# A change to a kernel

A Trainium2 kernel in raw Bass. Each change is traced through the code before it is run; then its result is given, and at the end why.

## The inputs

From the reference program:

~~~python
kernel_name = 'mk_conv_preact_d2_conv_nchw1024_r4_456f6f'
~~~

The reference program's inputs, by name, type and shape:

~~~text
x: float32 [16, 256, 32, 32]
L0_conv_W1: float32 [8, 16, 256]
L0_conv_b1: float32 [8, 16]
L0_conv_W2: float32 [8, 256, 16]
L0_conv_b2: float32 [8, 256]
L0_conv_Wg: float32 [8, 256]
L0_conv_bg: float32 [8]
L1_conv_in_proj_w: float32 [768, 256]
L1_conv_in_proj_b: float32 [768]
L1_conv_dw_w: float32 [256, 1, 3]
L1_conv_dw_b: float32 [256]
L1_conv_dbc_w: float32 [34, 256]
L1_conv_dbc_b: float32 [34]
L1_conv_A_log: float32 [2, 8]
L1_conv_Dparam: float32 [2]
L1_conv_mobius: float32 [2, 4]
L1_conv_out_proj_w: float32 [256, 256]
L1_conv_out_proj_b: float32 [256]
~~~

## The kernel

This version passes the check below. Parts that the changes do not touch are left out, as marked.

~~~python
import numpy as np
from contextlib import ExitStack
import concourse.bass as bass
from concourse import mybir
F32 = mybir.dt.float32
U32 = mybir.dt.uint32
ALU = mybir.AluOpType
ACT = mybir.ActivationFunctionType
AX = mybir.AxisListType
P = 128
B, C, IMG = 16, 256, 32
N = IMG * IMG
CT = C // P
H, S = 2, 8
E, R = 8, 16
NB = 2
PH = B // NB
NT = N // P
L = 16
CPT = P // L
NC = N // L
K1 = 1 + 2 * S
ROW = NB * (P + K1)
XROW = NB * (P + S + 1)
CROW = NB * (1 + S)
Q = NB * NT
HALF = 512
EPS = 1e-5
SEG, CUM = 0, Q * L
EEW = CUM + Q
ARG, BETWEEN, CTURN = EEW, EEW + 2 * Q, EEW + 3 * Q
D_CHUNK, D_UPTO, D_BLOCK, D_W = 0, NT, 2 * NT, 3 * NT
CONST_WIDTHS = dict(ident=P, after=P, upto=P, ones=P, fromstart=L, chunk=CPT, causal=P // 2, diag=L, gridcol=2 * NT,
                    block=P, behind=P, earlier=CPT, again=H * Q, own=NT, carry=P,
                    before=P, group=P)
SETUP_ONLY = ("before", "group")
CONST_AT = {}
# ... lines 38 to 41 left out
SETUP_W = sum(CONST_WIDTHS[_name] for _name in SETUP_ONLY)
CONST_W = _at - SETUP_W
PRM_P, PRM_S, PRM_B, PRM_BIAS, PRM_W = 0, 2, 4, 6, 12
GROUPS = ((0, 2 * NB), (2 * NB, B - 2 * NB))
# ... lines 46 to 65 left out
def build(nc, x_d, w1g_d, b1g_d, w2_d, b2_d, inw_d, inb_d, dww_d, dwb_d, dbcw_d, dbcb_d, alog_d,
          alogt_d, dpar_d, mob_d, outw_d, outb_d, const_d, out_d):
    with ExitStack() as ctx:
        def sb(name, width, dt=F32):
            return ctx.enter_context(nc.sbuf_tensor(name, [P, width], dt))
        def sem(name):
            return ctx.enter_context(nc.semaphore(name))
        def v(tensor, off, *dims, parts=P, p0=0):
            width = tensor.shape[1]
            assert off + sum(step * (count - 1) for step, count in dims) < width
            return bass.AP(tensor, p0 * width + off, [[width, parts]] + [list(d) for d in dims])
        xt_d = nc.dram_tensor("xt_scratch", [H * N, ROW], F32)
        yt_d = nc.dram_tensor("yt_scratch", [H * N, NB * P], F32)
        cd_d = nc.dram_tensor("cd_scratch", [H * N, S * NB], F32)
        HK = H * K1
        XB = 3
# ... lines 82 to 112 left out
        W_OFF = S * EEW
        HQ = H * Q
        DO, DN, UPTO = (k * HQ for k in (10, 11, 12))
        U = CT * B
        W1G, B1G, W2, B2 = 0, 272, 408, 664
        BN, A_SUM, A_SQ, MEAN, SQ, T, SQR = 2048, 2432, 2448, 2464, 2496, 2528, 2560
        VAR, MG, TMP, SC, RSTD, A_, B_, HID = 2688, 2720, 2752, 2784, 2816, 2848, 2880, 2912
        GROUP_AT = 3200
        STAGED = (xb[0], xb[1], xb[2], gt, big, xp, gt, big)
        BY_ACT = 4
        TIES, LATER, BASE, RANK = 16, 32, 48, 64
        ROW_TILES = 4
        INB, DWW, DWB, OUTB, DBCB, ANEG, DPAR, MOB, ANEGT = 0, 6, 12, 14, 16, 50, 66, 68, 84
        pj = [ctx.enter_context(nc.psum_tensor(f"pj{i}", [P, HALF], F32)) for i in range(4)]
        tp = [ctx.enter_context(nc.psum_tensor(f"tp{i}", [P, HALF], F32)) for i in range(2)]
        sg = ctx.enter_context(nc.psum_tensor("sg", [P, HALF], F32))
        st = ctx.enter_context(nc.psum_tensor("st", [P, HALF], F32))
        def const(name, *dims, off=0, parts=P):
            width = CONST_WIDTHS[name]
            table, at = (rseg, 0) if name == "before" else (cst, CONST_AT[name] - P)
            if name == "ident":
                table, at = dw, HK
            return v(table, at + off, *(dims or ((1, width),)), parts=parts)
# ... lines 136 to 138 left out
        out_stored = [[sem(f"out_stored{par}{b}") for b in range(NB)] for par in range(XB)]
        rows_scattered = sem("rows_scattered")
        x_rows_in = [sem(f"x_rows_in{h}") for h in range(H)]
        dbc_rows_in = sem("dbc_rows_in")
# ... lines 143 to 145 left out
        y_gathered = [sem(f"y_gathered{h}") for h in range(H)]
        staged_in = [[sem(f"staged_in{i}{b}") for b in range(NB)] for i in range(XB, PH)]
        proj_in = sem("proj_in")
        scores_ready = sem("scores_ready")
# ... lines 150 to 157 left out
        pool_set = sem("pool_set")
        mob_v = sem("mob_v")
        chain_v = sem("chain_v")
        chain_p = sem("chain_p")
        chain_a = sem("chain_a")
        stats_done = sem("stats_done")
        stats_done_a = sem("stats_done_a")
        setup_v = sem("setup_v")
        setup_a = sem("setup_a")
        params_ready = sem("params_ready")
        ranks_ready = sem("ranks_ready")
        pcur_ready = sem("pcur_ready")
        x_scaled = sem("x_scaled")
        a_full, a_drained = sem("a_full"), sem("a_drained")
        g_full, g_drained = sem("g_full"), sem("g_drained")
        e_full, e_drained = sem("e_full"), sem("e_drained")
        o_full, o_drained = sem("o_full"), sem("o_drained")
        r_drained = sem("r_drained")
        x_full, x_drained = sem("x_full"), sem("x_drained")
        r_full = sem("r_full")
        c_full = sem("c_full")
        y_full, y_drained = sem("y_full"), sem("y_drained")
        stage_ready = sem("stage_ready")
        conv_step = [sem(f"conv_step{ct}") for ct in range(CT)]
        xf_ready = sem("xf_ready")
        sp_v = sem("sp_v")
        sp_a = sem("sp_a")
        r_ready = sem("r_ready")
        sg_full = sem("sg_full")
        ee_ready = sem("ee_ready")
        w_ready = sem("w_ready")
        bc_step = sem("bc_step")
        bblk_ready = sem("bblk_ready")
        cblk_ready = sem("cblk_ready")
        m_step = sem("m_step")
        mblk_ready = sem("mblk_ready")
        st_full = sem("st_full")
        scan_step = sem("scan_step")
        carry_ready = sem("carry_ready")
        carry_full = sem("carry_full")
        states_ready = sem("states_ready")
        g_ready = sem("g_ready")
        z_ready = sem("z_ready")
        out_ready = sem("out_ready")
        pool_passed = sem("pool_passed")
        A_U, R_U, G_U, E_U, O_U = NB * 4, H * NB * 2, NB * 4, NB * 4, NB * 4
        X_U, Y_U = NB * NT, NB * H * 2
        BIAS_TILES = NT // 2
        BIAS_U = 1 + NT // BIAS_TILES
        def wait(eng, semaphore, value):
            if isinstance(value, int) and value <= 0:
                return
            eng.wait_ge(semaphore, value)
        def first(i):
            return isinstance(i, int) and i == 0
        def last_phase(i):
            return isinstance(i, int) and i == PH - 1
        def ends_next(i):
            return isinstance(i, int) and i >= PH - 2
        def residual_at(i):
            return stage if last_phase(i) else rs
        def x_loads(i):
            return 16 * (1 + i // XB)
        def x_landed(i, b):
            return x_in[i][b] if i < XB else staged_in[i - XB][b]
        def staged(i, b, ct, off=0, n=N):
            return v(STAGED[i], (b * CT + ct) * N + off, (1, n))
        def comparison(h, j, off, n):
            if j < ROW_TILES:
                tensor, at = ((crow, 2 * N), (mblk, 0))[h]
                at += sum(N - k * P for k in range(j)) // 2
                off -= j * P
            else:
                tensor, at = (bblk, cblk)[h], (j - ROW_TILES) * (N - ROW_TILES * P) // 2
                off -= ROW_TILES * P
            return v(tensor, at + off // 2, (1, n // 2)).bitcast(mybir.dt.bfloat16)
        def x_view(par, b, ct, off=0, n=N):
            return v(xb[par], (b * CT + ct) * N + off, (1, n))
        x_dram = x_d.rearrange("b (t p) n -> p b t n", p=P)
        out_dram = out_d.rearrange("b (t p) n -> p b t n", p=P)
        block = ctx.enter_context(nc.Block())
        @block.sync
        def _(sp):
            def load_x(i, par, b):
                at = i * NB + b
                sp.dma_start(v(xb[par], b * CT * N, (CT * N, 1), (N, CT), (1, N)), x_dram[:, at:at + 1]).then_inc(x_in[par][b], 16)
            def load_for_statistics(i):
                for b in range(NB):
                    if i < XB:
                        load_x(i, i, b)
                    else:
                        at = i * NB + b
                        sp.dma_start(v(STAGED[i], b * CT * N, (N, CT), (1, N)), x_dram[:, at]).then_inc(staged_in[i - XB][b], 16)
            sp.dma_start(v(small, MOB, (1, 8)), bass.AP(mob_d.tensor, 0, [[0, P], [1, 8]])).then_inc(grid_in, 16)
            sp.dma_start(cst[:, :], const_d[:, P:CONST_W]).then_inc(grid_in, 16)
            sp.dma_start(v(dw, HK, (1, P)), const_d[:, 0:P]).then_inc(grid_in, 16)
            load_for_statistics(0)
            load_for_statistics(1)
            sp.dma_start(v(inw, 0, (3 * C, CT), (1, 3 * C)), inw_d).then_inc(proj_in, 16)
            for ct in range(CT):
                sp.dma_start(v(dw, (1 - ct) * (HK + P), (1, HK)), dbcw_d[:, ct]).then_inc(proj_in, 16)
            load_for_statistics(2)
            load_for_statistics(3)
            sp.dma_start(v(outw, 0, (C, CT), (1, C)), outw_d).then_inc(proj_in, 16)
            load_for_statistics(4)
            load_for_statistics(5)
            for i in (6, 7):
                sp.wait_ge(stats_done, i - 2)
                sp.wait_ge(stats_done_a, min(i - 2, BY_ACT) * NB)
                load_for_statistics(i)
            def store_c(i):
                sp.wait_ge(rows_scattered, 256 * (i + 1))
                sp.dma_start(bass.AP(cd_d, 0, [[S * NB, P], [P * S * NB, H * NT], [1, S * NB]]),
                             bass.AP(xt_d, NB * (P + 1 + S), [[ROW, P], [P * ROW, H * NT], [1, S * NB]])).then_inc(c_stored, 16)
            def load_rows(i):
                if first(i):
                    sp.wait_ge(stats_done, 6)
                else:
                    sp.wait_ge(r_full, 2 * H * i)
                sp.dma_start(v(cn, 0, (CROW, H * NT), (1, CROW)),
                             bass.AP(xt_d, NB * (P + S), [[ROW, P], [P * ROW, H * NT], [1, CROW]])).then_inc(dbc_rows_in, 16)
                def by_places(h, off, width):
                    return (v(xp, h * NT * XROW + off, (XROW, NT), (1, width)),
                            bass.AP(xt_d, h * N * ROW + off, [[NT * ROW, P], [ROW, NT], [1, width]]))
                for h in range(H):
                    sp.dma_start(*by_places(h, NB * P, NB * (S + 1))).then_inc(dbc_rows_in, 16)
                for h in range(H):
                    sp.dma_start(*by_places(h, 0, NB * P)).then_inc(x_rows_in[h], 16)
            def load_c(i):
                sp.wait_ge(c_stored, 16 * (i + 1))
                if not first(i):
                    sp.wait_ge(y_full, i * Y_U)
                run = NT * L * S * NB
                for h in range(H):
                    sp.dma_start(v(crow, h * run, (1, run)), bass.AP(cd_d, h * CPT * run, [[run, CPT], [0, L], [1, run]])).then_inc(crow_in[h], 16)
            def store_y(i, h):
                sp.wait_ge(r_drained, i * R_U + (h + 1) * 4)
                for b, p0, parts, to in ((0, 0, P, 0), (1, 0, P // 2, P // 2), (1, P // 2, P // 2, 0)):
                    sp.dma_start(bass.AP(yt_d, (h * N + to * NT) * NB * P + b * P, [[NT * NB * P, parts], [NB * P, NT], [1, P]]),
                                 v(rs, h * NT * NB * P + b * P, (NB * P, NT), (1, P), parts=parts, p0=p0)).then_inc(y_stored[h], 16)
            def store_out(i, b):
                sp.wait_ge(out_ready, (i * NB + b + 1) * CT)
                at = i * NB + b
                sp.dma_start(out_dram[:, at:at + 1], v(xb[i % XB], b * CT * N, (CT * N, 1), (N, CT), (1, N))).then_inc(out_stored[i % XB][b], 16)
            def cycle(i):
                if 0 < i < PH - 2:
                    for b in range(NB):
                        sp.wait_ge(out_stored[(i - 1) % XB][b], 16 * ((i - 1) // XB + 1))
                        load_x(i + 2, (i + 2) % XB, b)
                for h in range(H):
                    store_y(i, h)
                if i < PH - 1:
                    store_c(i + 1)
                    load_rows(i + 1)
                    load_c(i + 1)
                for b in range(NB):
                    store_out(i, b)
            store_c(0)
            load_rows(0)
            load_c(0)
            for i in range(PH):
                cycle(i)
            for i in range(PH - XB, PH):
                for b in range(NB):
                    sp.wait_ge(out_stored[i % XB][b], 16 * (i // XB + 1))
        @block.gpsimd
        def _(pool):
            def hold(semaphore, value):
                if isinstance(value, int) and value <= 0:
                    return
                pool.wait_ge(semaphore, value)
                pool.sem_inc(pool_passed, 1)
            def scale_x(i, images=range(NB)):
                if i < NB:
                    hold(scales_ready, 1)
                else:
                    hold(pcur_ready, i + 1)
                par = i % XB
                for b in images:
                    hold(x_in[par][b], x_loads(i))
                    params = v(pcur, (par * NB + b) * PRM_W, (1, PRM_W))
                    for ct in range(CT):
                        last = nc.gpsimd.tensor_scalar(x_view(par, b, ct), x_view(par, b, ct),
                                                       params[:, PRM_P + ct:PRM_P + ct + 1],
                                                       params[:, PRM_B + ct:PRM_B + ct + 1], ALU.mult, ALU.add)
                    last.then_inc(x_scaled, 1)
            def scatter(i):
                for nt in range(NT):
                    if nt % BIAS_TILES == 0:
                        hold(stage_ready, i * BIAS_U + 2 + nt // BIAS_TILES)
                    if nt == 0:
                        hold(dbc_rows_in, 16 * (1 + H) * i)
                        for h in range(H):
                            hold(x_rows_in[h], 16 * i)
                        hold(c_stored, 16 * i)
                    for h in range(H):
                        k = h * NT + nt
                        pool.indirect_dma_start(
                            out=xt_d.ap(), out_offset=bass.IndirectOffsetOnAxis(ap=idx[:, k:k + 1], axis=0),
                            in_=v(stage, (nt * H + h) * ROW, (1, ROW)), in_offset=None).then_inc(rows_scattered, 16)
            def scattered(i):
                hold(rows_scattered, 256 * (i + 1))
            def gather(i, h):
                hold(y_stored[h], 48 * (i + 1))
                if h == 0:
                    hold(w_ready, H * (i + 1))
                for nt in range(NT):
                    k = h * NT + nt
                    pool.indirect_dma_start(
                        out=v(crow, k * NB * P, (1, NB * P)), out_offset=None, in_=yt_d.ap()[0:(h + 1) * N],
                        in_offset=bass.IndirectOffsetOnAxis(ap=idx[:, k:k + 1], axis=0)).then_inc(y_gathered[h], 16)
                if h == H - 1:
                    hold(y_gathered[0], 128 * (i + 1))
                    hold(y_gathered[1], 128 * (i + 1))
            def cycle(i):
                if 0 < i < PH - 2:
                    scale_x(i + 2, (0,))
                if i < PH - 1:
                    scatter(i + 1)
                if i < PH - 2:
                    scale_x(i + 2, (1,) if i else range(NB))
                if i < PH - 1:
                    scattered(i + 1)
                for h in range(H):
                    gather(i, h)
            def spread(h):
                nc.gpsimd.tensor_tensor(v(mblk, h * N, (P, NT), (1, P)), v(bc8, 7 * H * NT + h * NT, (1, NT), (0, P)),
                                        const("ident", (0, NT), (1, P)), ALU.mult).then_inc(diag_ready, 1)
            def compare(h, j):
                mine = v(m16, h * NT + j, (1, 1))
                lo, hi = ROW_TILES * P, j * P + P
                def row(a, b):
                    return v(crow, h * N + a, (1, b - a))
                last = nc.gpsimd.tensor_scalar(comparison(h, j, lo, hi - lo), row(lo, hi), mine, None, ALU.is_gt)
                if j < NT - 1:
                    nc.gpsimd.tensor_scalar(comparison(h, j, hi, N - hi), row(hi, N), mine, None, ALU.is_ge)
                else:
                    last.then_inc(compared, 1)
            nc.gpsimd.memset(onesb[:, :], 1.0)
            for h in range(H):
                for j in range(NT):
                    nc.gpsimd.memset(v(m16, BASE + h * NT + j, (1, 1)), float(h * N + (N - j * P if j < ROW_TILES else 0)))
            nc.gpsimd.memset(v(m16, LATER, (1, H * NT)), 0.0)
            nc.gpsimd.memset(v(rs, BN, (1, CT * B * 12)), 0.0).then_inc(pool_set, 1)
            hold(grid_in, 3 * 16)
            hold(scores_ready, 1)
            for h in range(H):
                spread(h)
            scale_x(0, (1,))
            hold(score_rows_out, 1)
            for h in range(H):
                for j in range(ROW_TILES, NT):
                    compare(h, j)
                scale_x(1, (h,))
            hold(ranks_ready, 1)
            scatter(0)
            scattered(0)
            for i in range(PH):
                cycle(i)
        @block.scalar
        def _(act):
            def bcast(src, n):
                return bass.AP(src.tensor, 0, [[0, P], [1, n]])
            act.dma_start(v(rseg, 0, (1, P)), const_d[:, CONST_W:CONST_W + P]).then_inc(weights_in, 16)
            act.dma_start(v(rs, GROUP_AT, (1, P)), const_d[:, CONST_W + P:CONST_W + 2 * P]).then_inc(weights_in, 16)
            act.dma_start(v(rs, W1G, (136, CT), (1, 136)), w1g_d).then_inc(weights_in, 16)
            act.dma_start(v(rs, B1G, (1, 136), parts=1), b1g_d).then_inc(weights_in, 16)
            act.dma_start(v(rs, W2, (1, C)), w2_d).then_inc(weights_in, 16)
            act.dma_start(v(rs, B2, (1, C), parts=E), b2_d).then_inc(weights_in, 16)
            act.dma_start(v(small, ANEG, (1, 16)), bcast(alog_d, 16)).then_inc(weights_in, 16)
            act.dma_start(v(small, ANEGT, (1, H)), alogt_d).then_inc(weights_in, 16)
            act.dma_start(v(small, INB, (1, 6)), inb_d).then_inc(weights_in, 16)
            act.wait_ge(mob_v, 1)
            nc.scalar.activation(v(small, MOB + 10, (1, 2)), v(small, MOB + 8, (1, 2)), ACT.Sqrt).then_inc(setup_a, 1)
            nc.scalar.preload_act_table_set("natural_log_exp_and_others")
            def statistics(i, b):
                image = i * NB + b
                spare = v(xf[b], 0, (1, N)), v(xf[b], N, (1, N))
                wait(act, stats_done_a, image - 1)
                act.wait_ge(x_landed(i, b), 16)
                src = staged(i, b, 1)
                nc.scalar.activation(spare[0], src, ACT.Identity, accum_out=v(rs, A_SUM + image, (1, 1)))
                nc.scalar.activation(spare[1], src, ACT.Square, accum_out=v(rs, A_SQ + image, (1, 1))).then_inc(stats_done_a, 1)
            def deviation(g, given):
                lo, n = GROUPS[g]
                variance = v(rs, VAR + lo, (B, CT), (1, n))
                nc.scalar.preload_act_table_set("sqrt_and_others")
                act.wait_ge(chain_v, g * V_CHAIN + given)
                nc.scalar.activation(variance, variance, ACT.Sqrt).then_inc(chain_a, 1)
            def softmax(g):
                n = GROUPS[g][1]
                act.wait_ge(chain_v, g * V_CHAIN + V_MAX)
                nc.scalar.activation(v(rs, HID, (1, E), parts=n), v(rs, HID, (1, E), parts=n), ACT.Exp,
                                     bias=v(rs, HID + 140, (1, 1), parts=n), accum_out=v(rs, HID + 141, (1, 1), parts=n)).then_inc(chain_a, 1)
            def sigmoid(g):
                lo, n = GROUPS[g]
                act.wait_ge(chain_p, g * P_CHAIN + P_EXPERT)
                nc.scalar.activation(v(rs, SC + lo, (B, CT), (1, n)), v(pj[3] if g else st, 0, (n, CT), (1, n)), ACT.Exp,
                                     scale=-1.0).then_inc(chain_a, 1)
            for i in range(2):
                for b in range(NB):
                    statistics(i, b)
            act.wait_ge(weights_in, 9 * 16)
            nc.scalar.activation(v(small, ANEG, (1, 16)), v(small, ANEG, (1, 16)), ACT.Exp).then_inc(setup_a, 1)
            nc.scalar.activation(v(small, ANEGT, (1, H)), v(small, ANEGT, (1, H)), ACT.Exp).then_inc(setup_a, 1)
            act.dma_start(v(small, DPAR, (1, 2)), bcast(dpar_d, 2)).then_inc(proj_in, 16)
            act.dma_start(v(small, DBCB, (1, H * K1)), bcast(dbcb_d, H * K1)).then_inc(proj_in, 16)
            act.dma_start(v(small, DWW, (1, 6)), dww_d).then_inc(proj_in, 16)
            act.dma_start(v(small, DWB, (1, 2)), dwb_d).then_inc(proj_in, 16)
            act.dma_start(v(small, OUTB, (1, 2)), outb_d).then_inc(proj_in, 16)
            act.wait_ge(score_rows, 1)
            for k in range(4):
                nc.scalar.copy(v(crow, k * HALF, (1, HALF)), pj[k][:, :])
            nc.scalar.copy(v(m16, 0, (1, H * NT)), v(sg, 0, (1, H * NT))).then_inc(score_rows_out, 1)
            deviation(0, V_VAR)
            nc.scalar.preload_act_table_set("natural_log_exp_and_others")
            softmax(0)
            statistics(2, 0)
            sigmoid(0)
            statistics(2, 1)
            deviation(0, V_VAR2)
            act.wait_ge(scales_ready, 1)
            nc.scalar.activation(x_view(0, 0, 1), x_view(0, 0, 1), ACT.Identity, bias=v(pcur, PRM_B + 1, (1, 1)),
                                 scale=v(pcur, PRM_P + 1, (1, 1))).then_inc(x_first, 1)
            statistics(3, 0)
            nc.scalar.preload_act_table_set("silu_and_others")
            act.wait_ge(proj_in, 9 * 16)
            def bias(par, b, ot):
                return v(pcur, (par * NB + b) * PRM_W + PRM_BIAS + ot, (1, 1))
            def project(i, par, b, ot):
                act.wait_ge(pcur_ready, i + 1)
                if b or not first(i):
                    act.wait_ge(conv_step[ot], (i * NB + b) * 3)
                for nt in range(2):
                    k = b * 4 + ot * 2 + nt
                    act.wait_ge(a_full, i * A_U + k + 1)
                    nc.scalar.activation(v(xs, ot * (N + 2) + 1 + nt * HALF, (1, HALF)), pj[k % 4][:, :], ACT.Silu,
                                         bias=bias(par, b, ot)).then_inc(a_drained, 1)
            def first_tap(i, b, ot):
                act.wait_ge(a_drained, i * A_U + b * 4 + ot * 2 + 2)
                wait(act, x_full, (i - 1) * X_U + (b + 1) * NT)
                nc.scalar.activation(v(xf[b], ot * N, (1, N)), v(xs, ot * (N + 2), (1, N)), ACT.Copy,
                                     scale=v(small, DWW + ot * 3, (1, 1))).then_inc(conv_step[ot], 1)
            def convolved(i, b):
                for ot in range(CT):
                    act.wait_ge(conv_step[ot], (i * NB + b + 1) * 3)
                    nc.scalar.activation(v(xf[b], ot * N, (1, N)), v(xf[b], ot * N, (1, N)), ACT.Silu,
                                         bias=v(small, DWB + ot, (1, 1))).then_inc(xf_ready, 1)
            def softplus(i):
                if not first(i):
                    nc.scalar.preload_act_table_set("natural_log_exp_and_others")
                act.wait_ge(sp_v, i * 10 + 1)
                nc.scalar.activation(v(dts, 64, (1, 64)), v(dts, 0, (1, 64)), ACT.Exp, scale=-1.0).then_inc(sp_a, 1)
                act.wait_ge(sp_v, i * 10 + 2)
                nc.scalar.activation(v(dts, 192, (1, 64)), v(dts, 128, (1, 64)), ACT.Ln).then_inc(sp_a, 1)
            def decays(i, h):
                act.wait_ge(sg_full, i * H + h + 1)
                wait(act, w_ready, i * H + h)
                wait(act, states_ready, (i * H + h - 1) * NT)
                if first(i) and h == 0:
                    act.wait_ge(stats_done, PH)
                for b in range(NB):
                    half = dict(parts=P // NB, p0=b * (P // NB))
                    nc.scalar.activation(v(dcy, h * D_W, (1, D_W), **half), v(sg, ARG + b * NT, (Q, 3), (1, NT), **half), ACT.Exp,
                                         scale=v(small, ANEGT + h, (1, 1), **half))
                for s in range(S):
                    last = nc.scalar.activation(v(big, s * EEW, (1, EEW)), v(sg, 0, (1, EEW)), ACT.Exp,
                                                scale=v(small, ANEG + h * S + s, (1, 1)))
                last.then_inc(ee_ready, 1)
            def rows_out(i, b, tiles=range(NT)):
                if b == 0 and tiles[0] == 0:
                    wait(act, rows_scattered, 256 * i)
                for nt in tiles:
                    act.wait_ge(x_full, i * X_U + b * NT + nt + 1)
                    o = nt * H * ROW
                    nc.scalar.copy(v(stage, o + b * P, (ROW, H), (1, P)), v(tp[nt % 2], 0, (P + HK, H), (1, P)))
                    nc.scalar.copy(v(stage, o + NB * P + b, (ROW, H), (NB, K1)),
                                   v(tp[nt % 2], P, (K1, H), (1, K1))).then_inc(x_drained, 1)
            def result(i, h, half):
                if h == 0 and half == 0:
                    wait(act, out_ready, i * NB * CT)
                if first(i) and h == 1 and half == 0:
                    act.wait_ge(params_ready, 1)
                act.wait_ge(r_full, (i * H + h) * 2 + half + 1)
                for b in range(NB):
                    nc.scalar.copy(v(rs, (h * NT + half * 4) * NB * P + b * P, (NB * P, 4), (1, P)),
                                   v(pj[2 * half + b], 0, (P, 4), (1, P))).then_inc(r_drained, 1)
            def gate(i, par, units):
                for k in units:
                    b, ct, nt = k // 4, k // 2 % 2, k % 2
                    if k == 0:
                        wait(act, o_full, i * O_U)
                        if first(i):
                            act.wait_ge(stats_done, 7)
                            act.wait_ge(pcur_ready, 2)
                    act.wait_ge(g_full, i * G_U + k + 1)
                    nc.scalar.activation(v(gt, (b * CT + ct) * N + nt * HALF, (1, HALF)), pj[k % 4][:, :], ACT.Silu,
                                         bias=bias(par, b, 4 + ct)).then_inc(g_drained, 1)
            def gate_again(i, b, ct):
                act.wait_ge(g_drained, i * G_U + b * 4 + ct * 2 + 2)
                g = v(gt, (b * CT + ct) * N, (1, N))
                nc.scalar.activation(g, g, ACT.Silu).then_inc(g_ready, 1)
            def residual(i, par, units=range(E_U)):
                if not last_phase(i):
                    for h in range(H):
                        act.wait_ge(y_stored[h], 48 * (i + 1))
                elif units[0] == 0:
                    act.wait_ge(rows_scattered, 256 * PH)
                for k in units:
                    ct, b, nt = k // 4, k // 2 % 2, k % 2
                    act.wait_ge(e_full, i * E_U + k + 1)
                    nc.scalar.activation(v(residual_at(i), (b * CT + ct) * N + nt * HALF, (1, HALF)), pj[k % 4][:, :], ACT.Silu,
                                         bias=bias(par, b, 2 + ct)).then_inc(e_drained, 1)
            def output(i, units):
                for k in units:
                    b, ot, nt = k // 4, k // 2 % 2, k % 2
                    if k % 4 == 0:
                        act.wait_ge(z_ready, i * 4 + 3 + b)
                    act.wait_ge(o_full, i * O_U + k + 1)
                    nc.scalar.activation(v(rs, (b * CT + ot) * N + nt * HALF, (1, HALF)), pj[k % 4][:, :], ACT.Silu,
                                         bias=v(small, OUTB + ot, (1, 1))).then_inc(o_drained, 1)
            def cycle(i):
                par = i % XB
                more, beyond = i < PH - 1, i < PH - 2
                if more:
                    rows_out(i + 1, 1)
# ... lines 584 to 645 left out
            convolved(1, 1)
            for i in range(PH):
                cycle(i)
        @block.vector
        def _(dve):
            n = [0]
            def link(ins):
                n[0] += 1
                ins.then_inc(setup_v, 1)
                dve.wait_ge(setup_v, n[0])
            def signal(ins, semaphore, number):
                ins.then_inc(semaphore, 1)
                dve.wait_ge(semaphore, number)
# ... lines 659 to 697 left out
            def count_rows(h, tiles):
                dve.wait_ge(score_rows_out, 1)
                for j in tiles:
                    last = nc.vector.tensor_scalar(comparison(h, j, j * P, N - j * P), v(crow, h * N + j * P, (1, N - j * P)), v(m16, h * NT + j, (1, 1)),
                                                   None, ALU.is_ge, ALU.add, accum_out=v(m16, LATER + h * NT + j, (1, 1)))
                    if j == ROW_TILES - 1:
                        last.then_inc(rows_counted, 1)
            def ties(h):
                for j in range(NT):
                    spare = v(dts, j * P // 2, (1, P // 2)) if j < 4 else v(rseg, P + (j - 4) * P // 2, (1, P // 2))
                    last = nc.vector.scalar_tensor_tensor(spare.bitcast(mybir.dt.bfloat16), v(crow, h * N + j * P, (1, P)), v(m16, h * NT + j, (1, 1)),
                                                          const("before"), ALU.is_equal, ALU.mult, accum_out=v(m16, TIES + h * NT + j, (1, 1)))
                link(last)
            def statistics(i, images=range(NB)):
                for b in images:
                    dve.wait_ge(x_landed(i, b), 16)
                    for ct in range(1 if i < BY_ACT else CT):
                        for half in range(2):
                            last = nc.vector.bn_stats(v(rs, BN + (ct * B + i * NB + b) * 12 + half * 6, (1, 6)), staged(i, b, ct, half * HALF, HALF))
                if images[-1] == NB - 1:
                    last.then_inc(stats_done, 1)
            def cols(g, at, tiles=CT):
                lo, n = GROUPS[g]
                return v(rs, at + lo, (B, tiles), (1, n))
            def bank(g, later=False):
                return (sg if later else pj[3]) if g else st
# ... lines 724 to 742 left out
            def group_variance(g, given, told):
                n = GROUPS[g][1]
                mean, square = (v(bank(g, given == P_SUMS2), k * CT * n, (n, CT), (1, n)) for k in range(2))
                dve.wait_ge(chain_p, g * P_CHAIN + given)
                link(nc.vector.tensor_copy(cols(g, MG), mean))
                link(nc.vector.tensor_tensor(cols(g, TMP), cols(g, MG), cols(g, MG), ALU.mult))
                link(nc.vector.tensor_tensor(cols(g, VAR), square, cols(g, TMP), ALU.subtract))
                signal(nc.vector.tensor_scalar(cols(g, VAR), cols(g, VAR), 0.0, EPS, ALU.max, ALU.add), chain_v, g * V_CHAIN + told)
            def hidden(g, off, *dims):
                return v(rs, HID + off, *dims, parts=GROUPS[g][1])
            def normed(g):
                group_variance(g, P_SUMS, V_VAR)
                link(nc.vector.tensor_tensor(cols(g, T), cols(g, MEAN), cols(g, MG), ALU.subtract))
                dve.wait_ge(chain_a, g * A_CHAIN + A_DEV)
                link(nc.vector.reciprocal(cols(g, RSTD), cols(g, VAR)))
                signal(nc.vector.tensor_tensor(cols(g, T), cols(g, T), cols(g, RSTD), ALU.mult), chain_v, g * V_CHAIN + V_Y)
            def routed(g):
                n = GROUPS[g][1]
                dve.wait_ge(chain_p, g * P_CHAIN + P_GATE)
                link(nc.vector.tensor_copy(hidden(g, 0, (1, 136)), v(bank(g), 64, (1, 136), parts=n)))
                link(nc.vector.reduce_max(hidden(g, 140, (1, 1)), hidden(g, 0, (1, E)), AX.X))
                signal(nc.vector.tensor_scalar(hidden(g, 140, (1, 1)), hidden(g, 140, (1, 1)), -1.0, None, ALU.mult), chain_v, g * V_CHAIN + V_MAX)
                link(nc.vector.tensor_tensor(cols(g, T), cols(g, MEAN), cols(g, MEAN), ALU.mult))
                link(nc.vector.tensor_tensor(cols(g, SQ), cols(g, SQ), cols(g, T), ALU.subtract))
            def experts(g):
                dve.wait_ge(chain_a, g * A_CHAIN + A_SOFTMAX)
                link(nc.vector.reciprocal(hidden(g, 142, (1, 1)), hidden(g, 141, (1, 1))))
                link(nc.vector.tensor_scalar(hidden(g, 0, (1, E)), hidden(g, 0, (1, E)), hidden(g, 142, (1, 1)), None, ALU.mult))
                signal(nc.vector.scalar_tensor_tensor(hidden(g, 8, (R, E), (1, R)), hidden(g, 8, (R, E), (1, R)), 0.0,
                                                      hidden(g, 0, (1, E), (0, R)), ALU.max, ALU.mult), chain_v, g * V_CHAIN + V_HID)
            def experts_turned(g):
                n = GROUPS[g][1]
                dve.wait_ge(chain_p, g * P_CHAIN + P_TURN)
                nc.vector.tensor_copy(v(rs, HID + 160, (1, n)), v(bank(g), 256, (1, n)))
                signal(nc.vector.tensor_copy(v(rs, HID + 180, (1, n), parts=E), v(bank(g), 256 + B, (1, n), parts=E)), chain_v, g * V_CHAIN + V_HIDT)
# ... lines 778 to 790 left out
            def home(g, off, *dims):
                lo, n = GROUPS[g]
                return v(prm if g else pcur, lo * PRM_W + off, *dims, (PRM_W, n))
            def scaled(g):
                dve.wait_ge(chain_a, g * A_CHAIN + A_DEV2)
                link(nc.vector.reciprocal(cols(g, RSTD), cols(g, VAR)))
                signal(nc.vector.scalar_tensor_tensor(cols(g, T), cols(g, MG), -1.0, cols(g, RSTD), ALU.mult, ALU.mult), chain_v, g * V_CHAIN + V_Q)
                nc.vector.tensor_copy(home(g, PRM_S, (1, CT)), cols(g, VAR))
                nc.vector.tensor_tensor(home(g, PRM_P, (1, CT)), cols(g, RSTD), cols(g, A_), ALU.mult)
                signal(nc.vector.tensor_tensor(home(g, PRM_B, (1, CT)), cols(g, B_), cols(g, RSTD), ALU.mult), scales_ready, g + 1)
            def biases(g, lo, count, given, semaphore):
                n = GROUPS[g][1]
                dve.wait_ge(chain_p, g * P_CHAIN + given)
                nc.vector.tensor_tensor(home(g, PRM_BIAS + lo, (1, count)), v(bank(g, True), 128 + lo * n, (n, count), (1, n)),
                                        v(small, INB + lo, (1, count), (0, n)), ALU.add).then_inc(semaphore, 1)
# ... lines 806 to 819 left out
            def take_params(i):
                if i == NB:
                    dve.wait_ge(params_ready, 1)
                if i >= XB:
                    dve.wait_ge(out_ready, (i - XB + 1) * NB * CT)
                    dve.wait_ge(e_drained, (i - XB + 1) * E_U)
                nc.vector.tensor_copy(v(pcur, i % XB * NB * PRM_W, (1, NB * PRM_W)),
                                      v(prm, i * NB * PRM_W, (1, NB * PRM_W))).then_inc(pcur_ready, 1)
            def convolve(i, b, tiles=range(CT)):
                for ot in tiles:
                    step = (i * NB + b) * 3
                    dst = v(xf[b], ot * N, (1, N))
                    tap = lambda k: v(xs, ot * (N + 2) + k, (1, N))
                    wt = lambda k: v(small, DWW + ot * 3 + k, (1, 1))
                    for k in (1, 2):
                        dve.wait_ge(conv_step[ot], step + k)
                        nc.vector.scalar_tensor_tensor(dst, tap(k), wt(k), dst, ALU.mult, ALU.add).then_inc(conv_step[ot], 1)
            def add_bias(i, b, lo, n):
                dve.wait_ge(x_drained, i * X_U + b * NT + lo + n)
                d = v(stage, lo * H * ROW + NB * P + b, (H * ROW, n), (ROW, H), (NB, K1))
                nc.vector.tensor_tensor(d, d, v(small, DBCB, (0, n), (K1, H), (1, K1)), ALU.add).then_inc(stage_ready, 1)
            AXO, UO, WO, LO, MO = (k * 2 * HQ for k in range(5))
            DB, DBE, CS = 0, Q * S, 2 * Q * S
            def part(h, off):
                return h * NT * XROW + NB * P + off
# ... lines 845 to 880 left out
            def state(h, g):
                return v(hs[h], g * P, (1, P))
# ... lines 883 to 896 left out
            def carried(i, h):
                ih = i * H + h
                dve.wait_ge(carry_full, ih + 1)
                nc.vector.tensor_copy(state(h, 0), v(st, 0, (1, P))).then_inc(states_ready, 1)
                for g in range(1, NT):
                    nc.vector.scalar_tensor_tensor(state(h, g), v(st, 0, (1, P)), v(dcy, h * D_W + D_UPTO + g - 1, (1, 1)), state(h, g),
                                                   ALU.mult, ALU.add).then_inc(states_ready, 1)
# ... lines 904 to 927 left out
            def turned_factors(i, h):
                ih = i * H + h
                dve.wait_ge(c_full, ih + 1)
                wait(dve, r_full, ih * 2)
                nc.vector.tensor_tensor(v(cblk, 0, (P, NT), (L, CPT), (1, L)), v(sg, CTURN, (1, NT), (0, CPT), (NT, L)),
                                        const("own", (0, NT), (1, CPT), (0, L)), ALU.mult).then_inc(cblk_ready, 1)
            def token_products(i, h):
                ih = i * H + h
                dve.wait_ge(ee_ready, ih + 1)
                dve.wait_ge(crow_in[h], 16 * (i + 1))
                for b in range(NB):
                    nc.vector.tensor_tensor(
                        v(big, W_OFF + b * NT * L, (Q * L, S), (L, NT), (1, L)),
                        v(big, SEG + b * NT * L, (EEW, S), (L, NT), (1, L)),
                        v(crow, h * NT * L * S * NB + b, (NB, S), (S * NB, NT), (NT * S * NB, L)), ALU.mult).then_inc((m_step, w_ready)[b], 1)
            def token_weights(i, h):
# ... lines 944 to 947 left out
                W = v(big, W_OFF, (Q * L, S), (L, Q), (1, L))
# ... lines 949 to 961 left out
            def weights_block(i, h):
                ih = i * H + h
                dve.wait_ge(m_step, ih * 6 + 6)
                wait(dve, r_full, ih * 2)
                nc.vector.tensor_tensor(v(mblk, 0, (P // 2, Q), (L, CPT // 2), (1, L)), v(m16, 0, (L, Q), (0, CPT // 2), (1, L)),
                                        const("causal", (0, Q), (L, CPT // 2), (1, L)), ALU.mult).then_inc(mblk_ready, 1)
            def gated(i, h, b):
                dve.wait_ge(g_ready, (i * NB + b) * CT + h + 1)
                for nq in range(2):
                    k = (h * NB + b) * 2 + nq
                    dve.wait_ge(y_full, i * Y_U + k + 1)
                    half_gate = v(gt, (b * CT + h) * N + nq * HALF, (1, HALF))
                    nc.vector.tensor_tensor(half_gate, v(tp[k % 2], 0, (1, HALF)), half_gate, ALU.mult).then_inc(y_drained, 1)
            def add_residual(i, h, b):
                o = (b * CT + h) * N
                dve.wait_ge(y_drained, i * Y_U + h * 4 + b * 2 + 2)
                dve.wait_ge(e_drained, i * E_U + h * 4 + b * 2 + 2)
                nc.vector.tensor_tensor(v(gt, o, (1, N)), v(gt, o, (1, N)), v(residual_at(i), o, (1, N)), ALU.add).then_inc(z_ready, 1)
            def output(i, par, b):
                for ot in range(CT):
                    dve.wait_ge(o_drained, i * O_U + b * 4 + ot * 2 + 2)
                    std = v(pcur, (par * NB + b) * PRM_W + PRM_S + ot, (1, 1))
                    nc.vector.scalar_tensor_tensor(x_view(par, b, ot), x_view(par, b, ot), std, v(rs, (b * CT + ot) * N, (1, N)),
                                                   ALU.mult, ALU.add).then_inc(out_ready, 1)
            def cycle(i):
                more, beyond = i < PH - 1, i < PH - 2
                if beyond and not first(i):
                    take_params(i + 2)
# ... lines 990 to 1093 left out
            factors(0, 0)
            for i in range(PH):
                cycle(i)
        @block.tensor
        def _(pe):
            def bank(g, later=False):
                return (sg if later else pj[3]) if g else st
            def group_sums(g, taken):
                lo, n = GROUPS[g]
                pe.wait_ge(chain_v, g * V_CHAIN + taken)
                nc.tensor.matmul(v(bank(g, taken == V_STATS2), 0, (1, 2 * CT * n)), v(rs, GROUP_AT, (1, P)), v(rs, MEAN + lo, (B, 2 * CT), (1, n)),
                                 start=True, stop=True).then_inc(chain_p, 1)
            def routes(g):
                lo, n = GROUPS[g]
                o = v(bank(g), 64, (1, 136), parts=n)
                pe.wait_ge(chain_v, g * V_CHAIN + V_Y)
                for ct in range(CT):
                    nc.tensor.matmul(o, v(rs, T + ct * B + lo, (1, n)), v(rs, W1G + ct * 136, (1, 136)), start=(ct == 0), stop=False)
                nc.tensor.matmul(o, const("ones", (1, n), parts=1), v(rs, B1G, (1, 136), parts=1), start=False, stop=True).then_inc(chain_p, 1)
            def turn_experts(g):
                n = GROUPS[g][1]
                pe.wait_ge(chain_v, g * V_CHAIN + V_HID)
                small_ident = const("ident", (1, n), parts=n)
                nc.tensor.transpose(v(bank(g), 256, (1, n)), v(rs, HID + 8, (1, P), parts=n), small_ident)
                nc.tensor.transpose(v(bank(g), 256 + B, (1, n), parts=E), v(rs, HID, (1, E), parts=n), small_ident).then_inc(chain_p, 1)
            def experts(g):
                n = GROUPS[g][1]
                pe.wait_ge(chain_v, g * V_CHAIN + V_HIDT)
                for ct in range(CT):
                    o = v(bank(g), ct * n, (1, n))
                    nc.tensor.matmul(o, v(rs, W2 + ct * P, (1, P)), v(rs, HID + 160, (1, n)), start=True, stop=False)
                    last = nc.tensor.matmul(o, v(rs, B2 + ct * P, (1, P), parts=E), v(rs, HID + 180, (1, n), parts=E), start=False, stop=True)
                last.then_inc(chain_p, 1)
            def shifts(g, tiles):
                lo, n = GROUPS[g]
                pe.wait_ge(chain_v, g * V_CHAIN + V_Q)
                for ot in tiles:
                    for ct in range(CT):
                        last = nc.tensor.matmul(v(bank(g, True), 128 + ot * n, (1, n)), v(inw, ct * 3 * C + ot * P, (1, P)),
                                                v(rs, T + ct * B + lo, (1, n)), start=(ct == 0), stop=(ct == CT - 1))
                last.then_inc(chain_p, 1)
            def score_lines():
                pe.wait_ge(grid_in, 3 * 16)
                for k in range(4):
                    if k % 2 == 0:
                        pe.wait_ge(diag_ready, k // 2 + 1)
                    nc.tensor.matmul(pj[k][:, :], const("ones"), v(mblk, k * HALF, (1, HALF)), start=True, stop=True)
                nc.tensor.matmul(v(sg, 0, (1, H * NT)), const("ident"), v(bc8, 7 * H * NT, (1, H * NT)), start=True, stop=True).then_inc(score_rows, 1)
            def count(h):
                pe.wait_ge(rows_counted, h + 1)
                pe.wait_ge(compared, h + 1)
                for i in range(1, NT):
                    tiles = range(min(i, ROW_TILES)) if i < ROW_TILES else range(NT)
                    for j in tiles:
                        last = nc.tensor.matmul(v(sg, 32 + h * NT + i, (1, 1)), comparison(h, j, i * P, P), onesb[:, 0:1],
                                                start=(j == 0), stop=(j == tiles[-1]))
                last.then_inc(counted, 1)
            def pj_slot(k, own, own_base, before):
                if k < 4:
                    if before:
                        wait(pe, *before[k])
                else:
                    pe.wait_ge(own, own_base + k - 3)
                return pj[k % 4]
            def four(semaphore, total):
                return [(semaphore, total - 3 + k) for k in range(4)]
            def tp_slot(k, own, own_base, before):
                if k < 2:
                    if before:
                        wait(pe, before[0], before[1] - 1 + k)
                else:
                    pe.wait_ge(own, own_base + k - 1)
                return tp[k % 2]
            def part(o, par, b, col, ot, nt):
                for ct in range(CT):
                    last = nc.tensor.matmul(o[:, :], v(inw, ct * 3 * C + col + ot * P, (1, P)),
                                            x_view(par, b, ct, nt * HALF, HALF), start=(ct == 0), stop=(ct == CT - 1))
                return last
            def project(i, b, before):
                if first(i) and b == 0:
                    pe.wait_ge(x_first, 2)
                else:
                    pe.wait_ge(x_scaled, i * NB + b)
                for k in range(4):
                    o = pj_slot(k, a_drained, i * A_U + b * 4, before)
                    part(o, i % XB, b, 0, k // 2, k % 2).then_inc(a_full, 1)
            def rows(i, b, before, tiles=range(NT)):
                pe.wait_ge(xf_ready, (i * NB + b + 1) * CT)
                for nt in tiles:
                    o = tp_slot(nt, x_drained, i * X_U + b * NT, before)
                    tile = lambda ct: v(xf[b], ct * N + nt * P, (1, P))
                    nc.tensor.matmul(v(o, 0, (1, P + HK)), tile(0), v(dw, HK, (1, P + HK)), start=True, stop=False,
                                     skip_group_check=True)
                    nc.tensor.matmul(v(o, P, (1, HK + P)), tile(1), v(dw, 0, (1, HK + P)), start=False, stop=True,
                                     skip_group_check=True).then_inc(x_full, 1)
            def segments(i, h):
                wait(pe, ee_ready, i * H + h)
                wait(pe, cblk_ready, i * H + h)
                dt = h * Q
                nc.tensor.matmul(v(sg, ARG, (Q, 2), (1, Q)), const("block"), v(dts, DO + dt, (UPTO - DO, 2), (1, Q)),
                                 start=True, stop=True)
                nc.tensor.matmul(v(sg, BETWEEN, (1, Q)), const("behind"), v(rbet, h * NB * CPT, (1, NB * CPT)),
                                 start=True, stop=True)
                nc.tensor.matmul(v(sg, CUM, (1, Q)), const("upto"), v(dts, DN + dt, (1, NB), (NB, NT)), start=True, stop=True)
                nc.tensor.matmul(v(sg, SEG, (1, Q * L)), const("after"), v(rseg, h * Q * L, (1, Q * L)), start=True, stop=True).then_inc(sg_full, 1)
            def x_rows(h, b, g, **own):
                return v(xp, (h * NT + g) * XROW + b * P, (1, P), **own)
# ... lines 1201 to 1214 left out
            def carry(i, h):
                ih = i * H + h
                pe.wait_ge(carry_ready, ih + 1)
                pe.wait_ge(scan_step, ih * NT + NT)
                nc.tensor.matmul(v(st, 0, (1, P)), cm[:, :], v(hs[h], NT * P, (1, P)), start=True, stop=True).then_inc(carry_full, 1)
            def turn_c(i, h):
                ih = i * H + h
                pe.wait_ge(bc_step, ih * 3 + 3)
                nc.tensor.transpose(v(sg, CTURN, (1, P)), v(bc8, 2 * Q * S, (1, P)), const("ident")).then_inc(c_full, 1)
            def within(i, h, half, before):
                for b in range(NB):
                    pj_slot(2 * half + b, None, None, before)
                if half == 0:
                    pe.wait_ge(mblk_ready, i * H + h + 1)
                for g in range(half * 4, half * 4 + 4):
                    for b in range(NB):
                        for p0 in (0, P // 2):
                            own = dict(parts=P // 2, p0=p0)
                            to = dict(parts=P // 2, p0=P // 2 - p0 if b else p0)
                            nc.tensor.matmul(v(pj[2 * half + b], g % 4 * P, (1, P), **to), v(mblk, (b * NT + g) * P // 2, (1, P // 2), **own),
                                             x_rows(h, b, g, **own), start=(g % 4 == 0), stop=False, skip_group_check=True)
            def from_states(i, h, half):
                ih = i * H + h
                if half == 0:
                    pe.wait_ge(cblk_ready, ih + 1)
                pe.wait_ge(states_ready, ih * NT + half * 4 + 4)
                for g in range(half * 4, half * 4 + 4):
                    for b in range(NB):
                        rows_of = dict(parts=CPT * S, p0=b * CPT * S)
                        last = nc.tensor.matmul(v(pj[2 * half + b], g % 4 * P, (1, P)), v(cblk, g * P, (1, P), **rows_of),
                                                v(hs[h], g * P, (1, P), **rows_of), start=False, stop=True, skip_group_check=True)
                last.then_inc(r_full, 1)
            def gate(i, par, units, before):
                for k in units:
                    b = k // 4
                    o = pj_slot(k % 4, None, None, before)
                    part(o, par, b, 2 * C, k // 2 % 2, k % 2).then_inc(g_full, 1)
            def residual(i, par, units, before):
                for k in units:
                    o = pj_slot(k, e_drained, i * E_U, before)
                    part(o, par, k // 2 % 2, C, k // 4, k % 2).then_inc(e_full, 1)
            def turn_back(i, h, before, images=range(NB)):
                pe.wait_ge(y_gathered[h], 128 * (i + 1))
                for k in (h * 4 + b * 2 + half for b in images for half in range(2)):
                    b, nq = k // 2 % 2, k % 2
                    o = tp_slot(k, y_drained, i * Y_U, before)
                    for e in range(4):
                        last = nc.tensor.transpose(v(o, e * P, (1, P)), v(crow, (h * NT + nq * 4 + e) * NB * P + b * P, (1, P)), const("ident"))
                    last.then_inc(y_full, 1)
            def output(i, before, units):
                for k in units:
                    b, ot, nt = k // 4, k // 2 % 2, k % 2
                    if k % 4 == 0:
                        pe.wait_ge(z_ready, i * 4 + 3 + b)
                    o = pj_slot(k, o_drained, i * O_U, before)
                    for h in range(CT):
                        last = nc.tensor.matmul(o[:, :], v(outw, h * C + ot * P, (1, P)),
                                                v(gt, (b * CT + h) * N + nt * HALF, (1, HALF)), start=(h == 0), stop=(h == CT - 1))
                    last.then_inc(o_full, 1)
            def begin(i):
                pe.wait_ge(r_ready, i * 2 + 2)
                segments(i, 0)
            def cycle(i):
                par = i % XB
                more, beyond = i < PH - 1, i < PH - 2
                chunk_sums(i, 0, 0)
                segments(i, 1)
# ... lines 1282 to 1366 left out
            turn_c(0, 0)
            for i in range(PH):
                cycle(i)
def kernel(**inputs):
# ... lines 1371 to 1374 left out
    def by_tile(a):
        return np.ascontiguousarray(a.reshape(-1, P, a.shape[-1]).transpose(1, 0, 2))
    def column(a):
        return np.ascontiguousarray(a.reshape(-1, P).T)
    def b_dt_c(a):
        a = a.reshape(H, K1, -1)
        return np.concatenate([a[:, 1:1 + S], a[:, :1], a[:, 1 + S:]], 1).reshape(H * K1, -1)
    table = constants()
    w1 = w[L0 + "W1"].reshape(E * R, C).T
    arrays = dict(
# ... lines 1385 to 1396 left out
        alogt=np.ascontiguousarray(np.tile(w[L1 + "A_log"].reshape(H, S).T, (NB * CPT, 1))),
# ... lines 1398 to 1404 left out
    for name, a in arrays.items():
        a = np.ascontiguousarray(a)
        feeds[f"in_{name}"] = a
        args.append(nc.dram_tensor(f"in_{name}", a.shape, mybir.dt.from_np(a.dtype), kind="ExternalInput").ap())
    out = nc.dram_tensor("out_0", (B, C, N), F32, kind="ExternalOutput").ap()
# ... lines 1410 to 1413 left out
~~~

## The check

Each version is built for the chip and then run in the instruction-level simulator with its race detector on. The run must end, and the outputs must be finite and agree with the reference within bounds. A version can fail by a data race, a semaphore race, a deadlock, NaN or inf, wrong values, a read of memory that it has not written, or a refusal by the build. The simulator fills memory that was never written with NaN and refuses most reads of bytes that still belong to an earlier tile.

## Change 1, to the kernel above

~~~diff
--- before.py
+++ after.py
@@ -355,8 +355,8 @@
                         pool.indirect_dma_start(
                             out=xt_d.ap(), out_offset=bass.IndirectOffsetOnAxis(ap=idx[:, k:k + 1], axis=0),
                             in_=v(stage, (nt * H + h) * ROW, (1, ROW)), in_offset=None).then_inc(rows_scattered, 16)
-            def scattered(i):
-                hold(rows_scattered, 256 * (i + 1))
+            def scattered(i, left=0):
+                hold(rows_scattered, 256 * (i + 1) - left)
             def gather(i, h):
                 hold(y_stored[h], 48 * (i + 1))
                 if h == 0:
@@ -377,9 +377,11 @@
                 if i < PH - 2:
                     scale_x(i + 2, (1,) if i else range(NB))
                 if i < PH - 1:
+                    scattered(i + 1, 128)
+                gather(i, 0)
+                if i < PH - 1:
                     scattered(i + 1)
-                for h in range(H):
-                    gather(i, h)
+                gather(i, 1)
             def spread(h):
                 nc.gpsimd.tensor_tensor(v(mblk, h * N, (P, NT), (1, P)), v(bc8, 7 * H * NT + h * NT, (1, NT), (0, P)),
                                         const("ident", (0, NT), (1, P)), ALU.mult).then_inc(diag_ready, 1)
~~~

### Trace

1. The diff, in order.
- Hunk 1: `scattered` gains `left=0`, so its threshold on `rows_scattered` becomes `256 * (i + 1) - left`.
- Hunk 2: in the pool's `cycle`, a hold with `left=128` precedes `gather(i, 0)`. The full hold moves between the two gathers, and `gather(i, 1)` comes last. Touched: `rows_scattered`, `pool_passed` (each `hold` adds 1), `stage`, `xt_scratch`, `yt_scratch`, `crow`, `y_gathered[0]`.

2. Counts on `rows_scattered`. `scatter(i)` issues NT * H = 16 indirect DMAs, each `.then_inc(rows_scattered, 16)`, so 256 per phase. The startup `scatter(0)` is followed by `scattered(0)`, default `left`, threshold 256: all of it has landed.
- Cycle 0: scatter(1) takes the total from 256 to 512. The new hold is at 512 - 128 = 384, the second at 512.
- Cycle 3: scatter(4), from 1024 to 1280; holds at 1152 and 1280.
- Cycle 6, the last with `i < PH - 1`: scatter(7), from 1792 to 2048; holds at 1920 and 2048.
- Cycle 7: no hold, both gathers only.
No threshold exceeds its total, so the counts are reachable.

3. Can the gathers now deadlock? `gather(i, 0)` needs `y_stored[0]` at 48 * (i + 1) and `w_ready` at 2 * (i + 1). On sync, `store_y(i, h)` for both h is queued before `store_c(i + 1)`, which waits for the full scatter. The scatters have already been issued when pool stops at the gather's holds, so they finish without pool going on. The moved full hold needs only those scatters. No new cycle appears in the printed lines.

4. Does gather 0 collide with a scatter in flight? Scatters read `stage` and write `xt_scratch`; gather 0 reads `yt_scratch` rows 0 to N - 1 and writes `crow` columns 0 to 8 * 256 - 1. These are different tensors. `idx` is read by both, which is harmless. Does `load_c(i + 1)` meet gather 0 in `crow`? It waits for `c_stored`, which follows rows_scattered 256 * (i + 2), and for `y_full` at (i + 1) * Y_U, and `turn_back` waits for `y_gathered[h]` at 128 * (i + 1). That closes it.

5. Do consumers of the scattered rows still see all of them? `store_c(i)` waits for 256 * (i + 1). `rows_out(i, ...)` waits for 256 * i before overwriting `stage`. The last-phase residual waits for 256 * PH. None relies on the weaker hold. The next `scatter(i + 2)` comes after the moved full hold in pool's program order. The data side closes.

6. `pool_passed` gets one more increment in each of cycles 0 to 6. No printed line waits on it. Some engine cycles are left out, so a hidden waiter cannot be judged.

7. Which increments meet the new threshold of 384? Between scatter(1)'s first DMA and the hold there is no other wait on `rows_scattered`; the holds on `stage_ready`, `dbc_rows_in`, `x_rows_in` and `c_stored` only gate issue. All 16 DMAs can therefore be outstanding together. Does the queue make the first 8 the ones that deliver 128? The Trainium skill's DMA page says that 16 SDMA engines finish independently and each posts its own +1, that two DMAs through the same engine are not ordered, and that an intermediate value does not tell which bytes have landed.
So 128 may be made of the eight first DMAs, or of parts of all sixteen, such as 8 from each. Different sets of increments can meet the wait.

8. Does this differ from other DMA waits? `y_gathered[h]` at 128 * (i + 1) is the whole of 8 DMAs; `y_stored[h]` at 48 the whole of 3; `dbc_rows_in` at 48 * i the whole of 3 per phase; `grid_in` 48, `weights_in` 144 and `proj_in` 144 are totals. Each asks for everything issued up to that point. The hold at 384 is the only printed pool wait that asks for half of an unordered batch. The later hold at 512 does not repair the earlier wait, whose ambiguity stands on its own.

9. Weighing. Buffer contents stay safe by steps 4 and 5, and no deadlock appears by step 3. What remains is the hold at 384 in cycle 0, first met with up to sixteen unordered DMA completions on one semaphore, and repeated through cycle 6. That fits a semaphore race even though no data depends on the partial count. The doubt is whether the detector treats one software queue's completions as ordered. The forecast is a semaphore race at the first partial hold.

Verdict before the run: it fails with a semaphore race (chance of passing: 21 in 100).

### Result

The version failed with a semaphore race.

~~~text
SemaphoreRace: Pool (I-618) waits for semaphore $114 rows_scattered >= 640, which can be met by Pool (I-563) (incremented it to 528), Pool (I-566) (incremented it to 544), Pool (I-569) (incremented it to 560), Pool (I-572) (incremented it to 576), Pool (I-575) (incremented it to 592), Pool (I-578) (incremented it to 608), Pool (I-581) (incremented it to 624), Pool (I-584) (incremented it to 640) and also by Pool (I-589) (incremented it to 656), Pool (I-592) (incremented it to 672), Pool (I-595) (incremented it to 688), Pool (I-598) (incremented it to 704), Pool (I-601) (incremented it to 720), Pool (I-604) (incremented it to 736), Pool (I-607) (incremented it to 752), Pool (I-610) (incremented it to 768): on hardware the wait may pass after either.
~~~

## Trying a fix

Step 7 found the fault; step 9 expected it at 384. The message's 640 is cycle 1's `scattered(2, 128)`: increments 528 to 640 or 656 to 768 can meet it. The repair tried is to count scatter's first eight DMAs before the other eight are issued, leaving eight in flight at `gather(i, 0)`.

~~~diff
--- before.py
+++ after.py
@@ -346,4 +346,6 @@
                     if nt % BIAS_TILES == 0:
                         hold(stage_ready, i * BIAS_U + 2 + nt // BIAS_TILES)
+                    if nt == BIAS_TILES:
+                        hold(rows_scattered, 256 * i + 128)
                     if nt == 0:
                         hold(dbc_rows_in, 16 * (1 + H) * i)
@@ -356,6 +358,6 @@
                             out=xt_d.ap(), out_offset=bass.IndirectOffsetOnAxis(ap=idx[:, k:k + 1], axis=0),
                             in_=v(stage, (nt * H + h) * ROW, (1, ROW)), in_offset=None).then_inc(rows_scattered, 16)
-            def scattered(i, left=0):
-                hold(rows_scattered, 256 * (i + 1) - left)
+            def scattered(i):
+                hold(rows_scattered, 256 * (i + 1))
             def gather(i, h):
                 hold(y_stored[h], 48 * (i + 1))
@@ -377,6 +379,4 @@
                 if i < PH - 2:
                     scale_x(i + 2, (1,) if i else range(NB))
-                if i < PH - 1:
-                    scattered(i + 1, 128)
                 gather(i, 0)
                 if i < PH - 1:
~~~

At `nt == BIAS_TILES` exactly 256 * i + 128 has been issued, so the new hold asks for all of it and the later eight DMAs are ordered after it. The full hold again asks for the whole total. The awaited DMAs are already issued, so no deadlock arises. Risks: `scatter(0)` adds one `pool_passed` increment, which a left-out waiter might count, and scatters overlapping `gather(i, 0)` might expose a hidden conflict. Both look unlikely. Chance of passing: 87 in 100.

The patched version passed the check.

The pass confirms that holding for the first eight DMAs before the rest are issued removes the race; the patched version was not run on a chip. It cures the fault but adds more order than the data needs: the two halves of each scatter, `scatter(0)` included, no longer overlap. The early `gather(i, 0)` stays. The risk seen in `pool_passed` was a guess at left-out lines; the run passed with its extra increment.

## Why change 1 failed

For a wait for at least a count of DMA increments, an increment that it did not count is safe only when ordered after the wait or after the increments that it counted. Here neither order exists: all sixteen DMAs are issued before the wait, and the Trainium skill's DMA page says that the engines a DMA runs on finish independently, so increments of the later eight may land before those of the first eight are complete. Before the change, each pool wait for a batch asked for its full total. As far as the printed code shows, only the checker objects, since no data rests on the partial count. A chip was not run.

The trace in hindsight. The forecast was right, by the right cause. Step 7 decided it. Step 9 expected the report at "the first partial hold", in cycle 0, but the message names the hold of cycle 1; why 384 was not reported is not shown. The result settles step 9's doubt whether the detector treats one software queue's completions as ordered: it does not. Step 6 left open a waiter on `pool_passed` in left-out lines; the patched version adds one more such increment, in `scatter(0)`, and still passed.

To carry over. When a wait on a DMA semaphore is lowered to part of a batch, check whether later DMAs of that batch are already issued on the same semaphore. If so, and if nothing orders their increments after those that the wait is to count, only the full count tells which have landed, and the wait races even where no data depends on it. A partial count is sound when the remaining increments are ordered after the wait, as when the rest is issued only after it, or after the increments that it counts.
